# A change to a kernel

A Trainium2 kernel in raw Bass. Each change is traced through the code before it is run; then its result is given, and at the end why.

## The inputs

From the reference program:

~~~python
kernel_name = 'mk_seq_postln_d1_jaxref_r8_74b03e'
~~~

The reference program's inputs, by name, type and shape:

~~~text
L0_attn_x: float32 [8, 1024, 128]
L0_attn_Wq: float32 [128, 128]
L0_attn_bq: float32 [128]
L0_attn_Wk1: float32 [128, 128]
L0_attn_bk1: float32 [128]
L0_attn_Wk2: float32 [128, 128]
L0_attn_bk2: float32 [128]
L0_attn_Wv1: float32 [128, 128]
L0_attn_bv1: float32 [128]
L0_attn_Wv2: float32 [128, 128]
L0_attn_bv2: float32 [128]
L0_attn_g1: float32 [16]
L0_attn_g2: float32 [16]
L0_attn_g3: float32 [16]
L0_attn_g4: float32 [16]
L0_attn_ln_g: float32 [128]
L0_attn_ln_b: float32 [128]
L0_attn_Wo: float32 [128, 128]
L0_attn_bo: float32 [128]
L0_ffn_router_w: float32 [8, 128]
L0_ffn_router_b: float32 [8]
L0_ffn_w1: float32 [8, 128, 512]
L0_ffn_b1: float32 [8, 512]
L0_ffn_w2: float32 [8, 512, 128]
L0_ffn_b2: float32 [8, 128]
L0_ffn_gamma: float32 [128]
L0_ffn_beta: float32 [128]
~~~

## The kernel

This version passes the check below.

~~~python
from contextlib import ExitStack
import concourse.bass as bass
from concourse import mybir
BATCHES, SEQ, C, HEADS, FF = 8, 1024, 128, 16, 512
HEAD = C // HEADS
EPS = 1e-5
TILE = 128
SEQ_TILES = SEQ // TILE
TILES = 4
GROUP = TILES * TILE
SEQ_GROUPS = SEQ // GROUP
GROUPS = BATCHES * SEQ_GROUPS
FCH = FF // 128
XW = C + 2
PERIOD = 4
def build(nc, x, Wq, bq, Wk1, bk1, Wk2, bk2, Wv1, bv1, Wv2, bv2, g1, g2, g3, g4, ln_g, ln_b, Wo, bo,
          w1, b1, w2, b2, gamma, beta, out):
    f32 = mybir.dt.float32
    f32r = mybir.dt.float32r
    ALU = mybir.AluOpType
    ACT = mybir.ActivationFunctionType
    x_v = x.rearrange("b (p t) c -> b p t c", t=SEQ_TILES)
    out_v = out.rearrange("b (p t) c -> b p t c", t=SEQ_TILES)
    ctx = ExitStack()
    with ctx:
        def sb(name, shape, dt=f32):
            return ctx.enter_context(nc.sbuf_tensor(name, shape, dt))
        def bank(name):
            return ctx.enter_context(nc.psum_tensor(name, [128, 512], f32))
        def sem(name):
            return ctx.enter_context(nc.semaphore(name))
        ident = sb("ident", [128, 128])
        ones = sb("ones", [128, 128])
        center = sb("center", [128, 128])
        inv_c = sb("inv_c", [128, 1])
        head_mask = sb("head_mask", [128, 128])
        w_raw = sb("w_raw", [128, 6, 128])
        AqT = sb("AqT", [128, XW])
        A_kv = sb("A_kv", [128, 5, 128])
        WoT = sb("WoT", [128, 128])
        Wog = sb("Wog", [128, 128])
        bv_rows = sb("bv_rows", [128, 3, 128])
        nbv_rows = sb("nbv_rows", [128, 2, 128])
        cols = sb("cols", [128, 4])
        gcols = sb("gcols", [128, 4])
        gmask = sb("gmask", [128, 4, 128])
        lnb_wide = sb("lnb_wide", [128, 128])
        bo_rows = sb("bo_rows", [128, 128])
        u_rows = sb("u_rows", [128, 128])
        w1_sb = sb("w1_sb", [128, FF])
        w1_hi = sb("w1_hi", [128, FF], f32r)
        w1_lo = sb("w1_lo", [128, FF], f32r)
        b1_sb = sb("b1_sb", [128, FCH])
        w2_sb = sb("w2_sb", [128, FCH, C])
        b2_rows = sb("b2_rows", [128, C])
        gamma_rows = sb("gamma_rows", [128, C])
        beta_rows = sb("beta_rows", [128, C])
        eps_col = sb("eps_col", [128, 1])
        warm = sb("warm", [128, 1])
        X = [sb(f"X{i}", [128, SEQ_TILES, XW]) for i in range(2)]
        G_sb = sb("G_sb", [128, XW])
        E_sb = sb("E_sb", [128, 2, 128])
        V_sb = sb("V_sb", [128, 2, 128])
        S_sb = sb("S_sb", [128, 2, 128])
        gv = sb("gv", [128, 2, 128])
        T_sb = sb("T_sb", [128, 2, 128])
        S12 = sb("S12", [128, 128])
        S12g = sb("S12g", [128, 2, 128])
        M_half = sb("M_half", [128, 128])
        M_sb = sb("M_sb", [128, 128])
        PT_sb = sb("PT_sb", [128, XW])
        P_sb = sb("P_sb", [128, XW])
        xT = sb("xT", [128, GROUP])
        zT = sb("zT", [128, GROUP])
        zT_sq = sb("zT_sq", [128, GROUP])
        xu = [sb(f"xu{i}", [128, TILES, C]) for i in range(2)]
        std1 = sb("std1", [128, TILES])
        rstd1 = sb("rstd1", [128, TILES])
        y1 = sb("y1", [128, TILES, C])
        st2 = sb("st2", [128, TILES // 2, 6])
        std2 = sb("std2", [128, TILES])
        rstd2 = sb("rstd2", [128, TILES])
        x1 = sb("x1", [128, TILES, C])
        x1T_hi = sb("x1T_hi", [128, GROUP], f32r)
        x1T_lo = sb("x1T_lo", [128, GROUP], f32r)
        x1b2 = [sb(f"x1b2{i}", [128, TILES, C]) for i in range(2)]
        x1beta = [sb(f"x1beta{i}", [128, TILES, C]) for i in range(2)]
        hT = sb("hT", [128, FCH, GROUP])
        y2 = sb("y2", [128, TILES, C])
        st3 = sb("st3", [128, TILES // 2, 6])
        std3 = sb("std3", [128, TILES])
        rstd3 = sb("rstd3", [128, TILES])
        y2n = sb("y2n", [128, TILES, C])
        y2g = sb("y2g", [128, TILES, C])
        y3 = sb("y3", [128, TILES, C])
        st4 = sb("st4", [128, TILES // 2, 6])
        std4 = sb("std4", [128, TILES])
        rstd4 = sb("rstd4", [128, TILES])
        res = [sb(f"res{i}", [128, TILES, C]) for i in range(2)]
        turn_ps = bank("turn_ps")
        z_ps = bank("z_ps")
        y_ps = bank("y_ps")
        up_ps = [bank("up_ps0"), bank("up_ps1"), bank("up_ps2")]
        down_ps = bank("down_ps")
        prep_ps = bank("prep_ps")
        var_ps = z_ps[:, 0:TILES]
        kv_ps = turn_ps[:, :].rearrange("p (j c) -> p j c", c=128)
        kv_loaded = sem("kv_loaded")
        bv_loaded = sem("bv_loaded")
        qo_loaded = sem("qo_loaded")
        attn_rows = sem("attn_rows")
        ffn_rows = sem("ffn_rows")
        x_loaded = [sem("x_loaded0"), sem("x_loaded1")]
        res_free = [sem("res_free0"), sem("res_free1")]
        const_set = sem("const_set")
        consts = sem("consts")
        kv_turned = sem("kv_turned")
        o_turned = sem("o_turned")
        lnb_ready = sem("lnb_ready")
        WoT_ready = sem("WoT_ready")
        A_ready = sem("A_ready")
        nbv_ready = sem("nbv_ready")
        u_done = sem("u_done")
        masks_ready = sem("masks_ready")
        u_ready = sem("u_ready")
        gram_done = sem("gram_done")
        ev_done = sem("ev_done")
        s_done = sem("s_done")
        pt_done = sem("pt_done")
        p_done = sem("p_done")
        xT_done = sem("xT_done")
        z_done = sem("z_done")
        var_done = sem("var_done")
        y_done = sem("y_done")
        x1T_done = sem("x1T_done")
        up_done = sem("up_done")
        down_done = sem("down_done")
        G_out = sem("G_out")
        PT_out = sem("PT_out")
        P_out = sem("P_out")
        xT_out = sem("xT_out")
        z_out = sem("z_out")
        std1_out = sem("std1_out")
        std2_out = sem("std2_out")
        std3_out = sem("std3_out")
        std4_out = sem("std4_out")
        x1hi_out = sem("x1hi_out")
        relu_out = sem("relu_out")
        EV_out = sem("EV_out")
        S_out = sem("S_out")
        w1_split = sem("w1_split")
        x1lo_out = sem("x1lo_out")
        r1_out = sem("r1_out")
        y1_out = sem("y1_out")
        st2_out = sem("st2_out")
        r2_out = sem("r2_out")
        x1_out = sem("x1_out")
        y2_out = sem("y2_out")
        st3_out = sem("st3_out")
        r3_out = sem("r3_out")
        y2n_out = sem("y2n_out")
        st4_out = sem("st4_out")
        r4_out = sem("r4_out")
        res_out = sem("res_out")
        xu_out = sem("xu_out")
        sq_out = sem("sq_out")
        m_step = sem("m_step")
        M_out = sem("M_out")
        x1b2_out = sem("x1b2_out")
        x1beta_out = sem("x1beta_out")
        y2g_out = sem("y2g_out")
        y3_out = sem("y3_out")
        def wait(eng, s, value):
            if isinstance(value, int) and value <= 0:
                return
            eng.wait_ge(s, value)
        def two(stats, k):
            return stats[:, :, k:6:3]
        def pairs(t, i):
            return t[:, 2 * i:2 * i + 2, :].rearrange("p t c -> p c t")
        def column(v):
            return v.rearrange("(p o) -> p o", o=1)
        def spread(v):
            return v.rearrange("(o c) -> o c", o=1).to_broadcast([128, C])
        def rows(t, n=TILES):
            return t.unsqueeze(1).to_broadcast([128, n, 128])
        def prepare(eng, b1_):
            wait(eng, S_out, b1_)
            wait(eng, pt_done, b1_ - 1)
            k = (b1_ - 1) * 4
            eng.tensor_tensor(gv[:, :, :], V_sb[:, :, :], gmask[:, 0:2, :], ALU.mult).then_inc(m_step, 1)
            eng.tensor_tensor(S12[:, :], S_sb[:, 0, :], S_sb[:, 1, :], ALU.mult).then_inc(m_step, 1)
            wait(eng, m_step, k + 2)
            eng.tensor_tensor(T_sb[:, :, :], S_sb[:, :, :], gv[:, :, :], ALU.mult).then_inc(m_step, 1)
            eng.tensor_tensor(S12g[:, :, :], rows(S12[:, :], 2), gmask[:, 2:4, :], ALU.mult).then_inc(m_step, 1)
            wait(eng, m_step, k + 4)
            eng.tensor_tensor(M_half[:, :], T_sb[:, 0, :], T_sb[:, 1, :], ALU.add).then_inc(M_out, 1)
            wait(eng, M_out, b1_ * 2 - 1)
            eng.tensor_tensor(M_sb[:, :], M_half[:, :], S12g[:, 0, :], ALU.add).then_inc(M_out, 1)
        class Step:
            def __init__(self, c, i=None):
                self.c, self.i = c, i
                self.s = c % PERIOD
                self.n = c if i is None else i * PERIOD + c
                def has(k):
                    return i is not None or 0 <= c + k < GROUPS
                self.cur, self.prev, self.nxt, self.nxt2 = has(0), has(-1), has(1), has(2)
                self.prep = c % 2 == 0 and has(2)
                self.gram = c % 2 == 1 and has(3)
            def seq(self, k):
                q = (self.c + k) // SEQ_GROUPS
                return q if self.i is None else self.i * (PERIOD // SEQ_GROUPS) + q
            def slot(self, k):
                return ((self.s + k) // SEQ_GROUPS) % 2
            def loads(self, k):
                q = (self.c + k) // PERIOD + 1
                return 16 * q if self.i is None else (self.i + q) * 16
        def run_steps(eng, body):
            first, loops = 1, (GROUPS - 4) // PERIOD
            for c in range(-2, first):
                body(Step(c))
            with eng.Fori(0, loops) as i:
                for c in range(first, first + PERIOD):
                    body(Step(c, i))
            for c in range(first + loops * PERIOD, GROUPS + 1):
                body(Step(c))
        ATTN_ROWS = 16 * (5 + 4 + 1)
        FFN_ROWS = 16 * 6
        block = ctx.enter_context(nc.Block())
        @block.sync
        def _(sp):
            def load_x(b, slot):
                sp.dma_start(X[slot][:, :, 0:C], x_v[b, :, :, :]).then_inc(x_loaded[slot], 16)
            for g in range(SEQ_GROUPS):
                sp.sem_inc(res_free[g], 16)
            load_x(0, 0)
            for i, w in enumerate((Wv1, Wv2, Wk1, Wk2)):
                sp.dma_start(w_raw[:, i, :], w[:, :]).then_inc(kv_loaded, 16)
            for i, v in enumerate((bv1, bv2, bv1)):
                sp.dma_start(bv_rows[:, i, :], spread(v)).then_inc(bv_loaded, 16)
            for i, w in enumerate((Wo, Wq)):
                sp.dma_start(w_raw[:, 4 + i, :], w[:, :]).then_inc(qo_loaded, 16)
            load_x(1, 1)
            def pair(b, last):
                for k in range(2):
                    if not last:
                        wait(sp, xu_out, (b + k) * 2 + 2)
                        wait(sp, xT_done, (b + k) * 2 + 2)
                        sp.dma_start(X[k][:, :, 0:C],
                                     x_v[b + (k + 2), :, :, :] if isinstance(b, int) else
                                     x_v[bass.ds(b + (k + 2), 1), :, :, :].rearrange("o p t c -> (o p) t c")
                                     ).then_inc(x_loaded[k], 16)
                    for g in range(SEQ_GROUPS):
                        n = (b + k) * 2 + g
                        wait(sp, res_out, n + 1)
                        o = (out_v[b + k, :, :, :] if isinstance(b, int) else
                             out_v[bass.ds(b + k, 1), :, :, :].rearrange("o p t c -> (o p) t c"))
                        sp.dma_start(o[:, g * TILES:(g + 1) * TILES, :], res[g][:, :, :]).then_inc(res_free[g], 16)
            with sp.Fori(0, BATCHES // 2 - 1) as i:
                pair(i * 2, False)
            pair(BATCHES - 2, True)
            for g in range(SEQ_GROUPS):
                sp.wait_ge(res_free[g], 16 * (BATCHES + 1))
        @block.gpsimd
        def _(pool):
            pool.memset(ident[:, :], 0.0).then_inc(const_set, 1)
            pool.memset(head_mask[:, :], 1.0).then_inc(const_set, 1)
            pool.wait_ge(const_set, 1)
            pool.affine_select(out=ident[:, :], in_=ident[:, :], compare_op=ALU.not_equal, fill=1.0, base=0,
                               pattern=[[-1, 128]], channel_multiplier=1).then_inc(consts, 1)
            for i in range(2):
                pool.memset(X[i][:, :, C:C + 1], 1.0)
                pool.memset(X[i][:, :, C + 1:XW], 0.0)
            pool.memset(ones[:, :], 1.0)
            pool.memset(center[:, :], -1.0 / C)
            pool.memset(inv_c[:, :], 1.0 / C)
            pool.memset(eps_col[:, :], EPS)
            pool.memset(AqT[:, C + 1:XW], 0.0).then_inc(consts, 1)
            pool.wait_ge(const_set, 2)
            blocks = head_mask[:, :].rearrange("p (h j) -> p h j", j=HEAD)
            pool.affine_select(out=blocks, in_=blocks, compare_op=ALU.is_ge, fill=0.0, base=0,
                               pattern=[[-HEAD, HEADS], [0, HEAD]], channel_multiplier=1).then_inc(const_set, 1)
            pool.wait_ge(const_set, 3)
            pool.affine_select(out=blocks, in_=blocks, compare_op=ALU.is_ge, fill=0.0, base=HEAD - 1,
                               pattern=[[HEAD, HEADS], [0, HEAD]], channel_multiplier=-1).then_inc(consts, 1)
            for i, g in enumerate((g1, g3, g4, g2)):
                pool.dma_start(gcols[:, i:i + 1],
                               g.rearrange("(h o) -> h o", o=1).to_broadcast([HEADS, HEAD])).then_inc(attn_rows, 16)
            for dst, v in ((cols[:, 0:1], bk1), (cols[:, 1:2], bk2), (AqT[:, C:C + 1], bq), (cols[:, 2:3], ln_g), (cols[:, 3:4], ln_b)):
                pool.dma_start(dst, column(v)).then_inc(attn_rows, 16)
            pool.dma_start(bo_rows[:, :], spread(bo)).then_inc(attn_rows, 16)
            for dst, v in ((b2_rows, b2[0, :]), (beta_rows, beta), (gamma_rows, gamma)):
                pool.dma_start(dst[:, :], spread(v)).then_inc(ffn_rows, 16)
            pool.dma_start(w1_sb[:, :], w1[0, :, :]).then_inc(ffn_rows, 16)
            with nc.allow_non_contiguous_dma(reason="b1 by columns, once"):
                pool.dma_start(b1_sb[:, :], b1[0, :].rearrange("(k p) -> p k", p=128)).then_inc(ffn_rows, 16)
            pool.dma_start(w2_sb[:, :, :], w2[0, :, :].rearrange("(k p) c -> p k c", p=128)).then_inc(ffn_rows, 16)
            pool.wait_ge(masks_ready, 1)
            def body(st):
                n, s = st.n, st.s
                if st.prep and st.c != -2:
                    prepare(pool, st.seq(2) + 1)
                if st.prev and st.c != GROUPS:
                    wait(pool, y2n_out, n)
                    pool.tensor_tensor(y2g[:, :, :], y2n[:, :, :], rows(gamma_rows[:, :]), ALU.mult).then_inc(y2g_out, 1)
                    wait(pool, y2g_out, n)
                    wait(pool, x1beta_out, n)
                    pool.tensor_tensor(y3[:, :, :], y2g[:, :, :], x1beta[(s - 1) % 2][:, :, :], ALU.add).then_inc(y3_out, 1)
                if st.nxt2:
                    m = n + 2
                    slot, g = st.slot(2), s % 2
                    wait(pool, x_loaded[slot], st.loads(2))
                    if st.c == -2:
                        pool.wait_ge(u_ready, 1)
                    wait(pool, y1_out, m - 1)
                    pool.tensor_tensor(xu[s % 2][:, :, :], X[slot][:, g * TILES:(g + 1) * TILES, 0:C],
                                       rows(u_rows[:, :]), ALU.add).then_inc(xu_out, 1)
                if st.nxt:
                    m = n + 1
                    wait(pool, x1_out, m + 1)
                    if st.c == -1:
                        pool.wait_ge(ffn_rows, FFN_ROWS)
                    wait(pool, y2_out, m - 1)
                    pool.tensor_tensor(x1b2[(s + 1) % 2][:, :, :], x1[:, :, :], rows(b2_rows[:, :]), ALU.add).then_inc(x1b2_out, 1)
                    wait(pool, y3_out, m - 1)
                    pool.tensor_tensor(x1beta[(s + 1) % 2][:, :, :], x1[:, :, :], rows(beta_rows[:, :]), ALU.add).then_inc(x1beta_out, 1)
            run_steps(pool, body)
        @block.scalar
        def _(act):
            act.wait_ge(consts, 2)
            act.activation(warm[:, :], eps_col[:, :], ACT.Sqrt)
            def output_weights():
                act.wait_ge(consts, 2)
                act.wait_ge(attn_rows, ATTN_ROWS)
                act.activation(lnb_wide[:, :], ones[:, :], ACT.Copy, scale=cols[:, 3:4]).then_inc(lnb_ready, 1)
                act.wait_ge(o_turned, 1)
                act.activation(WoT[:, :], down_ps[:, 0:128], ACT.Copy).then_inc(WoT_ready, 1)
                act.activation(Wog[:, :], down_ps[:, 0:128], ACT.Copy, scale=cols[:, 2:3]).then_inc(WoT_ready, 1)
            def std(src, dst, done, scale):
                act.activation(dst[:, :], src, ACT.Sqrt, bias=eps_col[:, :], scale=scale).then_inc(done, 1)
            def relu(st, k):
                n = st.n
                wait(act, up_done, n * FCH + (k + 1))
                act.activation(hT[:, k, :], up_ps[k % 3][:, :], ACT.Relu, bias=b1_sb[:, k:k + 1]).then_inc(relu_out, 1)
            def body(st):
                n, s = st.n, st.s
                if st.c == -2:
                    act.wait_ge(gram_done, 1)
                    act.activation(G_sb[:, :], prep_ps[:, 0:XW], ACT.Copy).then_inc(G_out, 1)
                    output_weights()
                if st.nxt:
                    m = n + 1
                    wait(act, z_done, m + 1)
                    wait(act, var_done, m)
                    act.activation(zT_sq[:, :], z_ps[:, :], ACT.Square, bias=P_sb[:, C:C + 1]).then_inc(sq_out, 1)
                    wait(act, y_done, m)
                    act.activation(zT[:, :], z_ps[:, :], ACT.Identity, bias=P_sb[:, C:C + 1]).then_inc(z_out, 1)
                if st.cur:
                    if st.c == 0:
                        act.wait_ge(ffn_rows, FFN_ROWS)
                    relu(st, 0)
                if st.prev:
                    wait(act, st3_out, n)
                    std(two(st3, 2), std3, std3_out, 1.0 / C)
                if st.cur:
                    relu(st, 1)
                    relu(st, 2)
                    relu(st, 3)
                if st.nxt:
                    wait(act, var_done, n + 2)
                    wait(act, r1_out, n + 1)
                    std(var_ps, std1, std1_out, 1.0)
                if st.nxt2:
                    m = n + 2
                    wait(act, xT_done, m + 1)
                    wait(act, z_done, m)
                    act.activation(xT[:, :], turn_ps[:, :], ACT.Copy).then_inc(xT_out, 1)
                if st.prep:
                    b = st.seq(2)
                    wait(act, pt_done, b + 1)
                    wait(act, p_done, b)
                    act.activation(PT_sb[:, :], prep_ps[:, 0:XW], ACT.Copy).then_inc(PT_out, 1)
                if st.nxt:
                    wait(act, st2_out, n + 2)
                    wait(act, r2_out, n + 1)
                    std(two(st2, 2), std2, std2_out, 1.0 / C)
                if st.prep:
                    b = st.seq(2)
                    wait(act, p_done, b + 1)
                    wait(act, z_done, b * 2)
                    act.activation(P_sb[:, 0:C + 1], prep_ps[:, 0:C + 1], ACT.Copy).then_inc(P_out, 1)
                if st.gram:
                    b = st.seq(3)
                    wait(act, gram_done, b + 1)
                    wait(act, ev_done, b)
                    wait(act, EV_out, b)
                    act.activation(G_sb[:, :], prep_ps[:, 0:XW], ACT.Copy).then_inc(G_out, 1)
                if st.nxt:
                    m = n + 1
                    wait(act, x1T_done, m + 1)
                    wait(act, up_done, m * FCH)
                    wait(act, x1lo_out, m)
                    act.activation(x1T_hi[:, :], turn_ps[:, :], ACT.Copy).then_inc(x1hi_out, 1)
                if st.prev:
                    wait(act, st4_out, n)
                    std(two(st4, 2), std4, std4_out, 1.0 / C)
            run_steps(act, body)
        @block.vector
        def _(dve):
            dve.wait_ge(consts, 1)
            dve.wait_ge(kv_turned, 1)
            dve.tensor_tensor(A_kv[:, 0:2, :], kv_ps[:, 0:2, :], rows(ident[:, :], 2), ALU.add)
            dve.tensor_tensor(A_kv[:, 2, :], kv_ps[:, 0, :], ident[:, :], ALU.add)
            dve.tensor_tensor(A_kv[:, 3:5, :], kv_ps[:, 2:4, :], rows(ident[:, :], 2), ALU.add).then_inc(A_ready, 1)
            dve.wait_ge(consts, 3)
            dve.tensor_tensor(center[:, :], center[:, :], ident[:, :], ALU.add)
            dve.wait_ge(bv_loaded, 16 * 3)
            dve.tensor_scalar(nbv_rows[:, :, :], bv_rows[:, 1:3, :], float(SEQ), None, ALU.mult).then_inc(nbv_ready, 1)
            dve.wait_ge(attn_rows, ATTN_ROWS)
            for i in range(4):
                dve.tensor_scalar(gmask[:, i, :], head_mask[:, :], gcols[:, i:i + 1], 1.0 / (SEQ * SEQ), ALU.mult, ALU.mult)
            dve.wait_ge(qo_loaded, 16 * 2)
            dve.tensor_tensor(AqT[:, 0:C], w_raw[:, 5, :], ident[:, :], ALU.add).then_inc(masks_ready, 1)
            def u_row():
                dve.wait_ge(u_done, 1)
                dve.tensor_tensor(u_rows[:, :], y_ps[:, 0:C], bo_rows[:, :], ALU.add).then_inc(u_ready, 1)
            def stats(t, st, done):
                for i in range(TILES // 2):
                    last = dve.bn_stats(st[:, i, :], pairs(t, i))
                last.then_inc(done, 1)
            def normalize(dst, src, st, rstd, done):
                for t in range(TILES):
                    last = dve.tensor_scalar(dst[:, t, :], src[:, t, :], st[:, t // 2, 3 * (t % 2) + 1:3 * (t % 2) + 2],
                                             rstd[:, t:t + 1], ALU.subtract, ALU.mult)
                last.then_inc(done, 1)
            def body(st):
                n, s = st.n, st.s
                if st.prev:
                    wait(dve, down_done, n)
                    wait(dve, x1b2_out, n)
                    dve.tensor_tensor(y2[:, :, :], down_ps[:, :].rearrange("p (t c) -> p t c", c=C),
                                      x1b2[(s - 1) % 2][:, :, :], ALU.add).then_inc(y2_out, 1)
                    wait(dve, y2_out, n)
                    stats(y2, st3, st3_out)
                if st.prep:
                    b = st.seq(2)
                    if st.c == -2:
                        dve.wait_ge(nbv_ready, 1)
                    wait(dve, ev_done, b + 1)
                    wait(dve, s_done, b)
                    wait(dve, M_out, b * 2)
                    dve.scalar_tensor_tensor(out=E_sb[:, :, :].rearrange("p j c -> p (j c)"),
                                             in0=bv_rows[:, 0:2, :].rearrange("p j c -> p (j c)"),
                                             scalar=G_sb[:, C:C + 1], in1=prep_ps[:, 0:256],
                                             op0=ALU.mult, op1=ALU.add)
                    dve.tensor_tensor(V_sb[:, :, :].rearrange("p j c -> p (j c)"), prep_ps[:, 256:512],
                                      nbv_rows[:, :, :].rearrange("p j c -> p (j c)"), ALU.add).then_inc(EV_out, 1)
                if st.c == -2:
                    u_row()
                if st.c == -1:
                    dve.wait_ge(ffn_rows, FFN_ROWS)
                    dve.tensor_copy(w1_hi[:, :], w1_sb[:, :]).then_inc(w1_split, 1)
                    dve.wait_ge(w1_split, 1)
                    dve.tensor_tensor(w1_lo[:, :], w1_sb[:, :], w1_hi[:, :].bitcast(f32), ALU.subtract).then_inc(w1_split, 1)
                if st.prev:
                    wait(dve, std3_out, n)
                    dve.reciprocal(rstd3[:, :], std3[:, :]).then_inc(r3_out, 1)
                    wait(dve, r3_out, n)
                    normalize(y2n, y2, st3, rstd3, y2n_out)
                if st.prep:
                    b = st.seq(2)
                    wait(dve, EV_out, b + 1)
                    wait(dve, s_done, b + 1)
                    for j in range(2):
                        last = dve.scalar_tensor_tensor(out=S_sb[:, j, :], in0=V_sb[:, 1 - j, :],
                                                        scalar=cols[:, j:j + 1],
                                                        in1=prep_ps[:, j * 128:(j + 1) * 128],
                                                        op0=ALU.mult, op1=ALU.add)
                    last.then_inc(S_out, 1)
                if st.c == -2:
                    prepare(dve, 1)
                if st.nxt:
                    m = n + 1
                    wait(dve, std1_out, m + 1)
                    dve.reciprocal(rstd1[:, :], std1[:, :]).then_inc(r1_out, 1)
                    wait(dve, r1_out, m + 1)
                    wait(dve, y_done, m + 1)
                    wait(dve, xu_out, m + 1)
                    for t in range(TILES):
                        last = dve.scalar_tensor_tensor(out=y1[:, t, :], in0=y_ps[:, t * C:(t + 1) * C],
                                                        scalar=rstd1[:, t:t + 1], in1=xu[(s + 1) % 2][:, t, :],
                                                        op0=ALU.mult, op1=ALU.add)
                    last.then_inc(y1_out, 1)
                    wait(dve, y1_out, m + 1)
                    stats(y1, st2, st2_out)
                if st.nxt:
                    m = n + 1
                    wait(dve, std2_out, m + 1)
                    dve.reciprocal(rstd2[:, :], std2[:, :]).then_inc(r2_out, 1)
                    wait(dve, r2_out, m + 1)
                    wait(dve, x1T_done, m)
                    wait(dve, x1beta_out, m)
                    normalize(x1, y1, st2, rstd2, x1_out)
                if st.c == GROUPS:
                    wait(dve, y2n_out, n)
                    dve.tensor_tensor(y2g[:, :, :], y2n[:, :, :], rows(gamma_rows[:, :]), ALU.mult).then_inc(y2g_out, 1)
                    wait(dve, y2g_out, n)
                    dve.tensor_tensor(y3[:, :, :], y2g[:, :, :], x1beta[(s - 1) % 2][:, :, :], ALU.add).then_inc(y3_out, 1)
                if st.prev:
                    wait(dve, y3_out, n)
                    stats(y3, st4, st4_out)
                if st.nxt:
                    m = n + 1
                    wait(dve, x1hi_out, m + 1)
                    wait(dve, up_done, m * FCH)
                    dve.tensor_tensor(x1T_lo[:, :], turn_ps[:, :], x1T_hi[:, :].bitcast(f32), ALU.subtract).then_inc(x1lo_out, 1)
                if st.prev:
                    wait(dve, std4_out, n)
                    dve.reciprocal(rstd4[:, :], std4[:, :]).then_inc(r4_out, 1)
                    wait(dve, r4_out, n)
                    wait(dve, res_free[(s - 1) % 2], st.seq(-1) * 16 + 16)
                    normalize(res[(s - 1) % 2], y3, st4, rstd4, res_out)
            run_steps(dve, body)
        @block.tensor
        def _(pe):
            def mm(o, lhsT, rhs, start=True, stop=True, **kw):
                return pe.matmul(o, lhsT, rhs, start=start, stop=stop, **kw)
            def turn_kv():
                pe.wait_ge(consts, 1)
                pe.wait_ge(kv_loaded, 16 * 4)
                for i in range(4):
                    last = pe.transpose(kv_ps[:, i, :], w_raw[:, i, :], ident[:, :])
                last.then_inc(kv_turned, 1)
            def turn_o():
                pe.wait_ge(qo_loaded, 16 * 2)
                pe.transpose(down_ps[:, 0:128], w_raw[:, 4, :], ident[:, :]).then_inc(o_turned, 1)
                pe.wait_ge(lnb_ready, 1)
                pe.wait_ge(WoT_ready, 2)
                mm(y_ps[:, 0:C], lnb_wide[:, :], WoT[:, :]).then_inc(u_done, 1)
            def gram(b1_, m, slot):
                wait(pe, x_loaded[slot], m)
                wait(pe, P_out, b1_ - 1)
                for t in range(SEQ_TILES):
                    last = mm(prep_ps[:, 0:XW], X[slot][:, t, 0:C], X[slot][:, t, :],
                              start=(t == 0), stop=(t == SEQ_TILES - 1))
                last.then_inc(gram_done, 1)
            def up(n, k):
                if isinstance(n, int) and n == 0:
                    pe.wait_ge(w1_split, 2)
                wait(pe, x1hi_out, n + 1)
                if k >= 3:
                    wait(pe, relu_out, n * FCH + (k - 2))
                part = slice(k * 128, (k + 1) * 128)
                mm(up_ps[k % 3][:, :], w1_hi[:, part], x1T_hi[:, :], start=True, stop=False)
                mm(up_ps[k % 3][:, :], w1_lo[:, part], x1T_hi[:, :], start=False, stop=False)
                wait(pe, x1lo_out, n + 1)
                mm(up_ps[k % 3][:, :], w1_hi[:, part], x1T_lo[:, :], start=False, stop=True).then_inc(up_done, 1)
            def attention_matrix(b):
                wait(pe, M_out, (b + 1) * 2)
                mm(prep_ps[:, 0:XW], M_sb[:, :], AqT[:, :], start=True, stop=False)
                mm(prep_ps[:, C:C + 1], S12g[:, 1, :], ones[:, 0:1], start=False, stop=True).then_inc(pt_done, 1)
            def body(st):
                n, s = st.n, st.s
                if st.c == -2:
                    turn_kv()
                    pe.wait_ge(consts, 2)
                    gram(1, 16, 0)
                    pe.wait_ge(A_ready, 1)
                if st.prep:
                    b = st.seq(2)
                    wait(pe, G_out, b + 1)
                    mm(prep_ps[:, 0:256], G_sb[:, 0:C], A_kv[:, 0:2, :].rearrange("p j c -> p (j c)"))
                    mm(prep_ps[:, 256:512], G_sb[:, C:C + 1].to_broadcast([128, 128]),
                       A_kv[:, 1:3, :].rearrange("p j c -> p (j c)")).then_inc(ev_done, 1)
                if st.c == -2:
                    turn_o()
                if st.nxt:
                    m = n + 1
                    wait(pe, xT_out, m + 1)
                    wait(pe, P_out, st.seq(1) + 1)
                    wait(pe, std1_out, m)
                    mm(z_ps[:, :], P_sb[:, 0:C], xT[:, :]).then_inc(z_done, 1)
                if st.cur:
                    up(n, 0)
                    up(n, 1)
                if st.prep:
                    b = st.seq(2)
                    wait(pe, EV_out, b + 1)
                    for j in range(2):
                        last = mm(prep_ps[:, j * 128:(j + 1) * 128], A_kv[:, 3 + j, :], E_sb[:, j, :])
                    last.then_inc(s_done, 1)
                if st.cur:
                    up(n, 2)
                    up(n, 3)
                if st.nxt:
                    m = n + 1
                    wait(pe, z_out, m + 1)
                    wait(pe, sq_out, m + 1)
                    for t in range(TILES):
                        last = mm(z_ps[:, t:t + 1], zT_sq[:, t * TILE:(t + 1) * TILE], inv_c[:, :])
                    last.then_inc(var_done, 1)
                    wait(pe, y1_out, m)
                    for t in range(TILES):
                        last = mm(y_ps[:, t * C:(t + 1) * C], zT[:, t * TILE:(t + 1) * TILE], Wog[:, :])
                    last.then_inc(y_done, 1)
                if st.c == -2:
                    pe.wait_ge(masks_ready, 1)
                if st.c == -1:
                    pe.wait_ge(u_ready, 1)
                if st.nxt2:
                    m = n + 2
                    slot, g = st.slot(2), s % 2
                    wait(pe, x_loaded[slot], st.loads(2))
                    wait(pe, x1lo_out, n + 1)
                    for t in range(TILES):
                        last = pe.transpose(turn_ps[:, t * TILE:(t + 1) * TILE], X[slot][:, g * TILES + t, 0:C], ident[:, :])
                    last.then_inc(xT_done, 1)
                if st.cur:
                    wait(pe, relu_out, n * FCH + FCH)
                    wait(pe, y2_out, n)
                    for t in range(TILES):
                        if t == 2 and st.prep:
                            attention_matrix(st.seq(2))
                        for k in range(FCH):
                            last = mm(down_ps[:, t * C:(t + 1) * C], hT[:, k, t * TILE:(t + 1) * TILE], w2_sb[:, k, :],
                                      start=(k == 0), stop=(k == FCH - 1))
                    last.then_inc(down_done, 1)
                elif st.prep:
                    attention_matrix(st.seq(2))
                if st.prep:
                    b = st.seq(2)
                    wait(pe, PT_out, b + 1)
                    mm(prep_ps[:, 0:C], PT_sb[:, 0:C], center[:, :])
                    mm(prep_ps[:, C:C + 1], center[:, :], PT_sb[:, C:C + 1]).then_inc(p_done, 1)
                if st.gram:
                    gram(st.seq(3) + 1, st.loads(3), st.slot(3))
                if st.nxt:
                    m = n + 1
                    wait(pe, x1_out, m + 1)
                    wait(pe, xT_out, min(n + 3, GROUPS) if isinstance(n, int) else n + 3)
                    for t in range(TILES):
                        last = pe.transpose(turn_ps[:, t * TILE:(t + 1) * TILE], x1[:, t, :], ident[:, :])
                    last.then_inc(x1T_done, 1)
            run_steps(pe, body)
_ATTN = ['x', 'Wq', 'bq', 'Wk1', 'bk1', 'Wk2', 'bk2', 'Wv1', 'bv1', 'Wv2', 'bv2', 'g1', 'g2', 'g3', 'g4',
         'ln_g', 'ln_b', 'Wo', 'bo']
_FFN = ['w1', 'b1', 'w2', 'b2', 'gamma', 'beta']
_INS = ['L0_attn_' + n for n in _ATTN] + ['L0_ffn_' + n for n in _FFN]
def kernel(**inputs):
    import numpy as _np
    import concourse.bacc as _bacc
    from concourse import mybir as _mybir
    from concourse.bass_utils import run_bass_kernel_spmd as _run
    nc = _bacc.Bacc("TRN2", target_bir_lowering=False, num_devices=1)
    arrays, args = {}, []
    for name in _INS:
        a = _np.ascontiguousarray(inputs[name])
        arrays[f"in_{name}"] = a
        args.append(nc.dram_tensor(f"in_{name}", a.shape, _mybir.dt.from_np(a.dtype), kind="ExternalInput").ap())
    out = nc.dram_tensor("out_0", (BATCHES, SEQ, C), _mybir.dt.float32, kind="ExternalOutput").ap()
    build(nc, *args, out)
    r = _run(nc, [arrays], core_ids=[0])
    return r.results[0]["out_0"]
~~~

## The check

Each version is built for the chip and then run in the instruction-level simulator with its race detector on. The run must end, and the outputs must be finite and agree with the reference within bounds. A version can fail by a data race, a semaphore race, a deadlock, NaN or inf, wrong values, a read of memory that it has not written, or a refusal by the build. The simulator fills memory that was never written with NaN and refuses most reads of bytes that still belong to an earlier tile.

## Change 1, to the kernel above

~~~diff
--- before.py
+++ after.py
@@ -107,6 +107,8 @@
         kv_ps = turn_ps[:, :].rearrange("p (j c) -> p j c", c=128)
         kv_loaded = sem("kv_loaded")
         bv_loaded = sem("bv_loaded")
+        bk_loaded = sem("bk_loaded")
+        ln_loaded = sem("ln_loaded")
         qo_loaded = sem("qo_loaded")
         attn_rows = sem("attn_rows")
         ffn_rows = sem("ffn_rows")
@@ -204,7 +206,8 @@
                 self.n = c if i is None else i * PERIOD + c
                 def has(k):
                     return i is not None or 0 <= c + k < GROUPS
-                self.cur, self.prev, self.nxt, self.nxt2 = has(0), has(-1), has(1), has(2)
+                self.cur, self.prev, self.prev2 = has(0), has(-1), has(-2)
+                self.nxt, self.nxt2 = has(1), has(2)
                 self.prep = c % 2 == 0 and has(2)
                 self.gram = c % 2 == 1 and has(3)
             def seq(self, k):
@@ -216,15 +219,15 @@
                 q = (self.c + k) // PERIOD + 1
                 return 16 * q if self.i is None else (self.i + q) * 16
         def run_steps(eng, body):
-            first, loops = 1, (GROUPS - 4) // PERIOD
+            first, loops = 2, (GROUPS - 5) // PERIOD
             for c in range(-2, first):
                 body(Step(c))
             with eng.Fori(0, loops) as i:
                 for c in range(first, first + PERIOD):
                     body(Step(c, i))
-            for c in range(first + loops * PERIOD, GROUPS + 1):
+            for c in range(first + loops * PERIOD, GROUPS + 2):
                 body(Step(c))
-        ATTN_ROWS = 16 * (5 + 4 + 1)
+        ATTN_ROWS = 16 * (4 + 1)
         FFN_ROWS = 16 * 6
         block = ctx.enter_context(nc.Block())
         @block.sync
@@ -238,6 +241,8 @@
                 sp.dma_start(w_raw[:, i, :], w[:, :]).then_inc(kv_loaded, 16)
             for i, v in enumerate((bv1, bv2, bv1)):
                 sp.dma_start(bv_rows[:, i, :], spread(v)).then_inc(bv_loaded, 16)
+            for dst, v in ((cols[:, 0:1], bk1), (cols[:, 1:2], bk2)):
+                sp.dma_start(dst, column(v)).then_inc(bk_loaded, 16)
             for i, w in enumerate((Wo, Wq)):
                 sp.dma_start(w_raw[:, 4 + i, :], w[:, :]).then_inc(qo_loaded, 16)
             load_x(1, 1)
@@ -286,9 +291,7 @@
             for i, g in enumerate((g1, g3, g4, g2)):
                 pool.dma_start(gcols[:, i:i + 1],
                                g.rearrange("(h o) -> h o", o=1).to_broadcast([HEADS, HEAD])).then_inc(attn_rows, 16)
-            for dst, v in ((cols[:, 0:1], bk1), (cols[:, 1:2], bk2), (AqT[:, C:C + 1], bq), (cols[:, 2:3], ln_g), (cols[:, 3:4], ln_b)):
-                pool.dma_start(dst, column(v)).then_inc(attn_rows, 16)
-            pool.dma_start(bo_rows[:, :], spread(bo)).then_inc(attn_rows, 16)
+            pool.dma_start(AqT[:, C:C + 1], column(bq)).then_inc(attn_rows, 16)
             for dst, v in ((b2_rows, b2[0, :]), (beta_rows, beta), (gamma_rows, gamma)):
                 pool.dma_start(dst[:, :], spread(v)).then_inc(ffn_rows, 16)
             pool.dma_start(w1_sb[:, :], w1[0, :, :]).then_inc(ffn_rows, 16)
@@ -305,6 +308,7 @@
                     pool.tensor_tensor(y2g[:, :, :], y2n[:, :, :], rows(gamma_rows[:, :]), ALU.mult).then_inc(y2g_out, 1)
                     wait(pool, y2g_out, n)
                     wait(pool, x1beta_out, n)
+                    wait(pool, res_out, n - 1)
                     pool.tensor_tensor(y3[:, :, :], y2g[:, :, :], x1beta[(s - 1) % 2][:, :, :], ALU.add).then_inc(y3_out, 1)
                 if st.nxt2:
                     m = n + 2
@@ -327,11 +331,13 @@
             run_steps(pool, body)
         @block.scalar
         def _(act):
+            for dst, v in ((cols[:, 2:3], column(ln_g)), (cols[:, 3:4], column(ln_b)), (bo_rows[:, :], spread(bo))):
+                act.dma_start(dst, v).then_inc(ln_loaded, 16)
             act.wait_ge(consts, 2)
             act.activation(warm[:, :], eps_col[:, :], ACT.Sqrt)
             def output_weights():
                 act.wait_ge(consts, 2)
-                act.wait_ge(attn_rows, ATTN_ROWS)
+                act.wait_ge(ln_loaded, 16 * 3)
                 act.activation(lnb_wide[:, :], ones[:, :], ACT.Copy, scale=cols[:, 3:4]).then_inc(lnb_ready, 1)
                 act.wait_ge(o_turned, 1)
                 act.activation(WoT[:, :], down_ps[:, 0:128], ACT.Copy).then_inc(WoT_ready, 1)
@@ -416,13 +422,15 @@
             dve.tensor_tensor(center[:, :], center[:, :], ident[:, :], ALU.add)
             dve.wait_ge(bv_loaded, 16 * 3)
             dve.tensor_scalar(nbv_rows[:, :, :], bv_rows[:, 1:3, :], float(SEQ), None, ALU.mult).then_inc(nbv_ready, 1)
-            dve.wait_ge(attn_rows, ATTN_ROWS)
-            for i in range(4):
-                dve.tensor_scalar(gmask[:, i, :], head_mask[:, :], gcols[:, i:i + 1], 1.0 / (SEQ * SEQ), ALU.mult, ALU.mult)
-            dve.wait_ge(qo_loaded, 16 * 2)
-            dve.tensor_tensor(AqT[:, 0:C], w_raw[:, 5, :], ident[:, :], ALU.add).then_inc(masks_ready, 1)
+            def factors():
+                dve.wait_ge(attn_rows, ATTN_ROWS)
+                for i in range(4):
+                    dve.tensor_scalar(gmask[:, i, :], head_mask[:, :], gcols[:, i:i + 1], 1.0 / (SEQ * SEQ), ALU.mult, ALU.mult)
+                dve.wait_ge(qo_loaded, 16 * 2)
+                dve.tensor_tensor(AqT[:, 0:C], w_raw[:, 5, :], ident[:, :], ALU.add).then_inc(masks_ready, 1)
             def u_row():
                 dve.wait_ge(u_done, 1)
+                dve.wait_ge(ln_loaded, 16 * 3)
                 dve.tensor_tensor(u_rows[:, :], y_ps[:, 0:C], bo_rows[:, :], ALU.add).then_inc(u_ready, 1)
             def stats(t, st, done):
                 for i in range(TILES // 2):
@@ -435,13 +443,6 @@
                 last.then_inc(done, 1)
             def body(st):
                 n, s = st.n, st.s
-                if st.prev:
-                    wait(dve, down_done, n)
-                    wait(dve, x1b2_out, n)
-                    dve.tensor_tensor(y2[:, :, :], down_ps[:, :].rearrange("p (t c) -> p t c", c=C),
-                                      x1b2[(s - 1) % 2][:, :, :], ALU.add).then_inc(y2_out, 1)
-                    wait(dve, y2_out, n)
-                    stats(y2, st3, st3_out)
                 if st.prep:
                     b = st.seq(2)
                     if st.c == -2:
@@ -455,7 +456,27 @@
                                              op0=ALU.mult, op1=ALU.add)
                     dve.tensor_tensor(V_sb[:, :, :].rearrange("p j c -> p (j c)"), prep_ps[:, 256:512],
                                       nbv_rows[:, :, :].rearrange("p j c -> p (j c)"), ALU.add).then_inc(EV_out, 1)
+                if st.prev:
+                    wait(dve, down_done, n)
+                    wait(dve, x1b2_out, n)
+                    dve.tensor_tensor(y2[:, :, :], down_ps[:, :].rearrange("p (t c) -> p t c", c=C),
+                                      x1b2[(s - 1) % 2][:, :, :], ALU.add).then_inc(y2_out, 1)
+                    wait(dve, y2_out, n)
+                    stats(y2, st3, st3_out)
+                if st.prep:
+                    b = st.seq(2)
+                    if st.c == -2:
+                        dve.wait_ge(bk_loaded, 16 * 2)
+                    wait(dve, EV_out, b + 1)
+                    wait(dve, s_done, b + 1)
+                    for j in range(2):
+                        last = dve.scalar_tensor_tensor(out=S_sb[:, j, :], in0=V_sb[:, 1 - j, :],
+                                                        scalar=cols[:, j:j + 1],
+                                                        in1=prep_ps[:, j * 128:(j + 1) * 128],
+                                                        op0=ALU.mult, op1=ALU.add)
+                    last.then_inc(S_out, 1)
                 if st.c == -2:
+                    factors()
                     u_row()
                 if st.c == -1:
                     dve.wait_ge(ffn_rows, FFN_ROWS)
@@ -467,17 +488,14 @@
                     dve.reciprocal(rstd3[:, :], std3[:, :]).then_inc(r3_out, 1)
                     wait(dve, r3_out, n)
                     normalize(y2n, y2, st3, rstd3, y2n_out)
-                if st.prep:
-                    b = st.seq(2)
-                    wait(dve, EV_out, b + 1)
-                    wait(dve, s_done, b + 1)
-                    for j in range(2):
-                        last = dve.scalar_tensor_tensor(out=S_sb[:, j, :], in0=V_sb[:, 1 - j, :],
-                                                        scalar=cols[:, j:j + 1],
-                                                        in1=prep_ps[:, j * 128:(j + 1) * 128],
-                                                        op0=ALU.mult, op1=ALU.add)
-                    last.then_inc(S_out, 1)
+                if st.prev2:
+                    wait(dve, std4_out, n - 1)
+                    dve.reciprocal(rstd4[:, :], std4[:, :]).then_inc(r4_out, 1)
+                    wait(dve, r4_out, n - 1)
+                    wait(dve, res_free[s % 2], st.seq(-2) * 16 + 16)
+                    normalize(res[s % 2], y3, st4, rstd4, res_out)
                 if st.c == -2:
+                    dve.wait_ge(masks_ready, 1)
                     prepare(dve, 1)
                 if st.nxt:
                     m = n + 1
@@ -514,12 +532,6 @@
                     wait(dve, x1hi_out, m + 1)
                     wait(dve, up_done, m * FCH)
                     dve.tensor_tensor(x1T_lo[:, :], turn_ps[:, :], x1T_hi[:, :].bitcast(f32), ALU.subtract).then_inc(x1lo_out, 1)
-                if st.prev:
-                    wait(dve, std4_out, n)
-                    dve.reciprocal(rstd4[:, :], std4[:, :]).then_inc(r4_out, 1)
-                    wait(dve, r4_out, n)
-                    wait(dve, res_free[(s - 1) % 2], st.seq(-1) * 16 + 16)
-                    normalize(res[(s - 1) % 2], y3, st4, rstd4, res_out)
             run_steps(dve, body)
         @block.tensor
         def _(pe):
~~~

### Trace

1. Hunks in order.
   - New semaphores `bk_loaded` and `ln_loaded`.
   - `Step` gains `prev2 = has(-2)`.
   - `run_steps`: `first` 2, `loops` `(GROUPS - 5) // PERIOD`, tail to `GROUPS + 2`. `ATTN_ROWS` becomes 16*(4+1).
   - sync loads bk1 and bk2 into `cols[:, 0:2]` on `bk_loaded`.
   - gpsimd keeps four `gcols` loads and bq, and gains `wait(pool, res_out, n - 1)` before `y3`.
   - scalar issues ln_g, ln_b and bo on `ln_loaded`; `output_weights` waits for 48.
   - vector: `gmask`/`AqT` move into `factors()`; `u_row` waits `ln_loaded`; E/V goes ahead of y2; S goes ahead of y2n; `res` moves from the end of the step to the next step under `prev2`; a `masks_ready` wait precedes `prepare(dve, 1)`.

2. Step ranges. GROUPS = 16, so loops = 11 // 4 = 2. The prologue runs -2..1, the loop covers 2..9 (c = 2..5, i = 0, 1), the tail 10..17. Inside the loop `has` is always true: n = 2 needs group 0 for `prev2`, and n = 9 needs group 12 for `gram`; both exist. `c == -2`, `-1`, `0` and `GROUPS` all fall outside the loop. In the tail, `prep` holds at 10 and 12, `gram` at 11. Step 17 has only `prev2`. Each group 0..15 gets `res` once, at steps 2..17.

3. Indices of the moved `res`. At n = 2: `std4_out` >= 1, `res[0]`, `seq(-2)` = 0, `res_free[0]` >= 16, which sync's initial `sem_inc` supplies. At n = 7 (c = 3, i = 1): `seq(-2)` = 2 + 0 = 2, group 5 is batch 2, slot 3 % 2 = 1, threshold 48. At n = 17: `std4_out` >= 16, `res[1]`, `seq(-2)` = 7, threshold 128, which is the initial 16 plus seven stores. Sync's last wait, 16*9 = 144, follows the eighth store.

4. Is y3 of group n-2 overwritten before the late `normalize(res...)` reads it? gpsimd writes y3 for group n-1 at step n, and now waits `res_out` >= n-1, meaning groups 0..n-2 are out. At n = 1 the value is 0 and is skipped; at n = 5 it is 4, so group 3 is done. At step 16 the Vector engine writes y3 itself, after its own `prev2` read in the same step; `wait(dve, y2g_out, n)`, whose increment is on the `y2g` multiply issued after that read, stands before the write, and several other vector instructions with semaphore waits lie between. Group 14's data is consumed first.

5. st4, std4 and rstd4 now live across a step boundary. `stats(y3, st4, ...)` for group n-1 comes after `prev2` in step n and behind `wait(dve, y3_out, n)`, so the mean columns of group n-2 are read first on the same engine. The Scalar engine's read of st4 for group n-2 is behind `wait(dve, std4_out, n - 1)`. The Scalar engine rewrites std4 only after `wait(act, st4_out, n)`, whose increment is issued after the reciprocal and its `r4_out` wait. The reciprocal-to-normalize read has `wait(dve, r4_out, n - 1)`. No unordered pair here.

6. Does the new gpsimd wait form a cycle? In step n gpsimd needs S_out (even n), y2n_out n, then res_out n-1. The Vector engine issues S, y2n, `res`, and only later waits `y3_out` n. `res` needs std4_out n-1, from the end of the Scalar engine's step n-1, itself needing st4_out n-1 from vector step n-1. That chain goes backward in steps only.

7. Sync is the tighter question, since it loads batch B+2 only after `res_out` for batch B-1, whose last group 2B-1 now appears at vector step 2B+1. PE's `gram` for batch B+2 is also in step 2B+1. Take B = 2: group 3 is written at vector step 5, and PE's gram for batch 4 is at step 5. Before its `res`, vector step 5 needs down_done 5 (PE step 4), x1b2_out 5 (gpsimd step 4) and std3_out 5. Scalar step 5 before std3 needs z_done 7 and up_done 21, both issued by PE in step 5 ahead of `gram`. PE's z needs xT_out 7, from scalar step 4. Sync can therefore reach the load while PE is parked at gram. gpsimd's `xu` for batch 4 is at step 6, and the later transposes too. Tight, but acyclic.

8. Removing the end-of-step `std4_out` wait drops a join with the whole scalar step. Vector writes that the Scalar engine reads are st2, st3 and st4, each covered by std2_out, std3_out, std4_out. E/V at the head reads `prep_ps` after `wait(dve, ev_done, b + 1)`, and PE wrote that after G_out, so the scalar read of the bank is over. `turn_ps` is read by x1T_lo after x1hi_out, and PE overwrites after x1lo_out. Nothing hung on the lost join.

9. Moved E/V and S. E/V keeps `s_done` b and `M_out` 2b, so old E_sb and V_sb are consumed. S waits s_done b+1; PE issues that after up(0) and up(1), neither of which needs y2 of this step. S_sb's old readers in `prepare` ended by `M_out` 2b. At prep step 2 (b = 2) ev_done 3 comes from PE's first instructions of the step, fed by gram at step 1. No wait points forward.

10. Startup data. cols 0 and 1 are read in S after bk_loaded 32 (two loads); cols 2, 3 after ln_loaded 48 (three loads) on scalar; bo_rows after 48 on vector. gcols and bq: four plus one loads give 80, equal to `ATTN_ROWS`. Full totals are waited, as the Trainium skill's DMA page requires. Issuing from SP and ACT is HWDGE, with no cast or accumulate, so legal. The cols writers touch disjoint columns.

11. Startup order. vector step -2 now runs E/V, S, factors, u_row, prepare. gpsimd blocks on masks_ready before its body, but nothing up to factors needs gpsimd's body: consts and attn loads precede that wait. PE reaches ev_done, turn_o (needs lnb and WoT from scalar), then s_done before its own masks_ready wait. `gmask` into `prepare` is closed by the new masks_ready wait. PE reads AqT behind M_out and therefore behind factors. PE writes y_ps in step -1 before its explicit u_ready wait; that write needs z_out, hence P_out, pt_done and M_out 2, issued after u_row on the Vector engine. y_ps stays ordered.

12. Weighing: no fault was reached. The riskiest access is the one-step-late read of y3 in `normalize(res[s % 2], y3, ...)`, closed by `wait(pool, res_out, n - 1)`; next is the sync/gram dependence of step 7, which holds by program order. The forecast is a pass.

Verdict before the run: it passes the check (chance of passing: 90 in 100).

### Result

The version passed the check.

## Why change 1 passed

A near version failed with a data race:

~~~text
RaceCondition: Single-core race (core 0)
READ(gmask) without proper synchronization with prior op WRITE(gmask) which is DVE instruction #10, but this READ is only synchronized with DVE instructions through #9.
Prior Instruction I-953 : DVE TensorScalarPtr wait:S[attn_rows]>=80 out=[dt.float32@gmask_set:[[512, 128], [1, 128]]] in=[dt.float32@head_mask_set:[[128, 128], [1, 128]], dt.float32@gcols_set:[[4, 128], [1, 1]], 0.00000095367431640625] op0=AluOpType.mult reverse0=False op1=AluOpType.mult reverse1=False apply_transpose=False is_tensor_scalar_addr=False is_scalar_tensor_tensor=False is_tensor_tensor_scan=False negate_second_output=False 
[cut]
~~~

From that version to this one:

~~~diff
--- before.py
+++ after.py
@@ -309,4 +309,5 @@
                     wait(pool, y2g_out, n)
                     wait(pool, x1beta_out, n)
+                    wait(pool, res_out, n - 1)
                     pool.tensor_tensor(y3[:, :, :], y2g[:, :, :], x1beta[(s - 1) % 2][:, :, :], ALU.add).then_inc(y3_out, 1)
                 if st.nxt2:
@@ -495,4 +496,5 @@
                     normalize(res[s % 2], y3, st4, rstd4, res_out)
                 if st.c == -2:
+                    dve.wait_ge(masks_ready, 1)
                     prepare(dve, 1)
                 if st.nxt:
~~~

The change moves the `gmask` writes into `factors()`, which now runs after S. `prepare(dve, 1)` still opens with `wait(eng, S_out, b1_)`, then reads `gmask[:, 0:2, :]`. In the earlier kernel the `gmask` writes stood before S, so the increment `last.then_inc(S_out, 1)` came after them and that wait covered them. Now it does not.

Counting the vector instructions in the changed order: three `A_kv`, `center`, `nbv_rows`, E, V, two S make 9, and the first `gmask` write is the tenth. The near version's message says exactly this: the read is synchronized "through #9", while the write is "DVE instruction #10", `I-953`. The reader is likely the `gv` product on the same engine; the printed part does not name it.

The line `dve.wait_ge(masks_ready, 1)` closes it. `masks_ready` is incremented by the `AqT` add, issued after all four `gmask` writes.

The rule comes from the message: on VectorE the checker wants a wait or an explicit drain even on one engine. The Trainium skill's VectorE page agrees that the engine's own drain after every op does not make a same-engine read-after-write safe, yet it measured one intervening op as enough, and the `AqT` and `u_rows` adds intervene. Whether the `gmask` pair would harm a chip is unclear; not run. The other added line, `wait(pool, res_out, n - 1)`, closes a different pair, the `y3` one of step 4, which the printed part of the message does not name.

The trace in hindsight. Step 11 decided it: "`gmask` into `prepare` is closed by the new masks_ready wait" is the pair in the message, though stated without the count and not named in step 12's ranking.

Step 4 is false in "several other vector instructions with semaphore waits lie between": at step 16 only one, the `y2g` multiply, stands there, with waits on `y2n_out` and `y2g_out`; order still holds.

Step 7 is false in "x1b2_out 5 (gpsimd step 4)": the first increment is at step -1, so the fifth is at step 3; the argument stands.

Step 5 is false in "st4, std4 and rstd4 now live across a step boundary": `st4` and `std4` do, but `rstd4` is written by the reciprocal and read by `normalize` inside one `prev2` block; its ordering argument stands.

The pass settles step 7's doubt about sync and `gram` for the simulator.

To carry over. When a block of writes moves later on one VectorE queue, recheck each reader on that same queue: its waits must cover the moved writes, as the increment of a compute instruction at or after them does, or an explicit drain must stand between.
